# A change to a kernel

A Trainium2 kernel in raw Bass. Each change is traced through the code before it is run; then its result is given, and at the end why.

## The inputs

The reference program's inputs, by name, type and shape:

~~~text
L0_attn_x: float32 [1, 1024, 256]
L0_attn_wq: float32 [256, 256]
L0_attn_wk: float32 [256, 256]
L0_attn_wv: float32 [256, 256]
L0_attn_wo: float32 [256, 256]
L0_ffn_gate_weight: float32 [64, 256]
L0_ffn_w_gate: float32 [64, 256, 96]
L0_ffn_w_up: float32 [64, 256, 96]
L0_ffn_w_down: float32 [64, 96, 256]
~~~

## The kernel

This version passes the check below. Parts that the changes do not touch are left out, as marked.

~~~python
import math
from contextlib import ExitStack
import concourse.bass as bass
from concourse import mybir
F32 = mybir.dt.float32
F32R = mybir.dt.float32r
BF16 = mybir.dt.bfloat16
I32 = mybir.dt.int32
U32 = mybir.dt.uint32
ALU = mybir.AluOpType
ACT = mybir.ActivationFunctionType
AX = mybir.AxisListType
P = 128
N = 1024
D = 256
NT = N // P
DC = D // P
H = 16
DK = D // H
HG = 4
G = H // HG
VW = 32
E = 64
K = 8
I = 96
ROW = 320
EXP, DEST, WGT = D, D + K, D + 2 * K
LROW = D + 3 * K
W_ROW = DC * 2 * I + D
MASKED = -1.0e30
# ... lines 31 to 34 left out
EG = 4
QUADS = E // EG
XT = P // EG
SPARE_TILES = (2,) + 7 * (1,) + 8 * (0,)
SPARES = [(q, s) for q in range(QUADS) for s in range(SPARE_TILES[q])]
CAP = P + XT * max(SPARE_TILES)
RING = 4
NB = 2 * EG
LEFT_QUADS = 16
LEFTS = EG * LEFT_QUADS
Q_ROW = EG * W_ROW + (EG + 1) * LROW
BOUNDED = "the tables are made with first slots clamped to PAIRS and experts to E - 1"
B_BANKS, PV_BANKS, A_BANKS = (0, 1, 2), (3, 4), (5, 6, 7)
T_BANKS, GU_BANKS, DOWN_BANKS, LATE_A_BANKS = (0, 1), (2, 3), (4, 5), (6, 7)
# ... lines 49 to 72 stand in the diff
    return P + XT * SPARE_TILES[q]
def a_units(i):
    width = (i + 1) * P
    return [(0, width)] if width <= 512 else [(0, 512), (512, width - 512)]
def key_tiles(c):
    return list(range((c + 1) * CT))
B_STEPS = [(g, c, kt) for g, c in BLOCKS for kt in key_tiles(c)]
def first_step(m):
    return B_STEPS.index(BLOCKS[m] + (0,))
def last_step(m):
    return first_step(m) + len(key_tiles(BLOCKS[m][1])) - 1
def queries(s):
    g, c, kt = B_STEPS[s]
    return max(kt * P - c * HALF, 0), HALF
def on_diagonal(s):
    g, c, kt = B_STEPS[s]
    return kt >= c * CT
# ... lines 90 to 112 stand in the diff
            here += [("sort", 0), ("sort", 1), ("sorted",)]
        if s == WEIGHT_STEP:
            here.append(("weights",))
        if s in TILE_STEPS:
# ... lines 117 to 131 left out
    def steps(first, end):
        for s in range(first, end + LAG):
            extra = others(s)
            if s < end:
# ... lines 136 to 146 stand in the diff
                        extra = extra[1:]
                order.extend(extra)
            else:
                order.append(("pv", s - LAG))
# ... lines 151 to 153 left out
    stream, late_stream = stream[:late], stream[late:]
# ... lines 155 to 162 left out
def expert_order(late_stream):
    order = [("begin",), ("T", "tile", 0), ("T", "tile", 1)]
    order += [("T", "spare", i) for i in range(SPARE_TILES[0])]
    for n in range(E + DOWN_LAG):
        q, j = divmod(n, EG)
        if n < E:
            order.append(("GU", n))
        if n + 2 < E:
            order.append(("T", "tile", n + 2))
        if j == 2:
# ... lines 173 to 180 stand in the diff
            order += [("D", "spare", i) for i in range(spares_until(q - 1), spares_until(q))]
    assert not late_stream
    order.append(("leftovers",))
# ... lines 184 to 187 left out
def build(nc, x, cos, sin, w_in, w_out, w_gu, w_down, out):
    ctx = ExitStack()
    with ctx:
        def sb(name, shape, dt=F32):
            return ctx.enter_context(nc.sbuf_tensor(name, shape, dt))
        def sem(name):
            return ctx.enter_context(nc.semaphore(name))
# ... lines 195 to 201 stand in the diff
        rows = sb("rows", [P, NT, ROW])
# ... lines 203 to 213 stand in the diff
        stats = sb("stats", [P, NT, 6])
        moments = sb("moments", [P, NT, 2])
        rstd = sb("rstd", [P, NT])
# ... lines 217 to 233 stand in the diff
        att = sb("att", [P, NT, D])
        logits = sb("logits", [P, NT, E])
        top_v = sb("top_v", [P, NT, K])
# ... lines 237 to 278 left out
        steps_i = sb("steps_i", [P, 1], I32)
        def part_of(flat, n, width, rows_=P):
# ... lines 281 to 288 stand in the diff
            sizes = {n: d for n, d in zip("abcd", dims)}
            return flat[:, first:first + math.prod(dims)].rearrange(f"p ({names}) -> p {names}", **sizes)
        xgT = region(probs_flat, 0, 2, EG, DC * CAP).rearrange("p o j (c n) -> p o j c n", c=DC)
# ... lines 292 to 305 left out
        def front_sb(name, shape, dt=F32):
            return front.enter_context(nc.sbuf_tensor(name, shape, dt))
        cos_sb = front_sb("cos_sb", [P, NT, DK])
        sin_sb = front_sb("sin_sb", [P, NT, DK])
        w_in_sb = front_sb("w_in_sb", [P, DC, WIN])
# ... lines 311 to 323 stand in the diff
        def spare_rows(i):
            q, s = SPARES[i]
# ... lines 326 to 331 left out
        ps = ctx.enter_context(nc.psum_tensor("ps", [P, 8, 512], F32))
# ... lines 333 to 335 left out
        s_rope_tab = sem("rope_tables_loaded")
        s_const = sem("constants_ready")
# ... lines 338 to 345 stand in the diff
        s_ident = sem("identity_ready")
        s_xn = sem("rows_normalised")
# ... lines 348 to 351 left out
        s_vlog = sem("v_and_logits_out")
# ... lines 353 to 369 stand in the diff
        s_chosen = sem("chosen_ready")
# ... lines 371 to 397 left out
        s_turn = sem("tile_may_be_written")
# ... lines 399 to 405 stand in the diff
        a_no = {unit: n for n, unit in enumerate(a_order)}
        first_expert, last_expert = order.index(("begin",)), order.index(("leftovers",))
        early_units = sum(unit in a_no for unit in order[:first_expert])
# ... lines 409 to 426 left out
        def of_quad(numbers, q):
            if q < 0:
# ... lines 429 to 437 stand in the diff
        block = ctx.enter_context(nc.Block())
        @block.sync
        def _(sp):
            xv = x.rearrange("(t p) d -> t p d", p=P)
            w_in_rows = w_in.rearrange("(c p) n -> p c n", p=P)
            for t in range(NT):
                sp.dma_start(x_sb[:, t, :], xv[t]).then_inc(s_x[t], 16)
                if t == 1:
# ... lines 446 to 520 stand in the diff
                    min_val=0, max_val=PAIRS, skip_runtime_bounds_check_because=BOUNDED)
                return v
            def load_rows(q, v):
# ... lines 524 to 527 left out
                for j in range(EG):
                    sp.dma_start(xg[b][:, j, :], slots[bass.ds(v[2 * j], P), 0:LROW]).then_inc(s_xg[b], 16)
                    for i in range(spares_until(q), spares_until(q + 1)):
                        first = P + XT * SPARES[i][1]
                        sp.dma_start(spare_rows(i)[j * XT:(j + 1) * XT, :],
                                     slots[first:PAIRS + CAP, :][bass.ds(v[2 * j], XT), 0:LROW]).then_inc(s_xg[b], 16)
# ... lines 534 to 544 left out
            def load_quad(q):
                v = quad_values(q)
                load_rows(q, v)
# ... lines 548 to 562 stand in the diff
            place_negmax(3, 1)
            def left_loads(s):
                b = QUADS % RING
# ... lines 566 to 568 left out
                sp.wait_ge(s_meta, QUADS - RING + 1)
                if isinstance(s, int):
                    sp.wait_ge(s_dn, of_quad(d_no, QUADS - RING))
# ... lines 572 to 587 left out
            for u in range(NB):
                done = 16 * (E // NB)
# ... lines 590 to 594 left out
            for t in range(NT):
                if t < CT:
                    sp.wait_ge(s_ad, a_no[("out", t)] + 1)
                else:
                    sp.wait_ge(s_added, t - CT + 1)
# ... lines 600 to 602 left out
        def _(pool):
            chained = [0]
            def link(ins):
                chained[0] += 1
                ins.then_inc(s_pchain, 1)
                pool.wait_ge(s_pchain, chained[0])
            link(pool.memset(ident[:, :], 0.0))
            pool.affine_select(out=ident[:, :], in_=ident[:, :], compare_op=ALU.not_equal, fill=1.0, base=0,
                               pattern=[[-1, P]], channel_multiplier=1).then_inc(s_ident, 1)
            pool.memset(zero[:, :], 0.0).then_inc(s_zero, 1)
# ... lines 613 to 636 stand in the diff
                    pool.affine_select(out=mask_qk[:, :], in_=mask_qk[:, :], compare_op=ALU.is_ge, fill=MASKED,
                                       base=HALF - P, pattern=[[-1, HALF]], channel_multiplier=1).then_inc(s_const, 1)
                if n == 4:
                    pool.iota(rows[:, :, DEST:DEST + K], [[K * P, NT], [1, K]], base=0, channel_multiplier=K,
                              allow_small_or_imprecise_dtypes=True).then_inc(s_const, 1)
                    pool.iota(part[:, :], [[0, 1]], base=0, channel_multiplier=1,
                              allow_small_or_imprecise_dtypes=True).then_inc(s_const, 1)
                if n == 6:
                    pool.iota(trash[:, :, 0:EG], [[EG * P, 2], [P, EG]], base=PAIRS, channel_multiplier=1,
                              allow_small_or_imprecise_dtypes=True).then_inc(s_const, 1)
                    pool.iota(trash[:, :, EG], [[P, 2]], base=PAIRS + NB * P, channel_multiplier=1,
                              allow_small_or_imprecise_dtypes=True).then_inc(s_const, 1)
                if n == 6:
                    pool.iota(numbers[:, :], [[1, E]], base=0, channel_multiplier=0,
                              allow_small_or_imprecise_dtypes=True).then_inc(s_const, 1)
                    pool.memset(caps[:, 0:EG], float(cap(0))).then_inc(s_const, 1)
                    wide = EG * sum(n > 0 for n in SPARE_TILES)
                    link(pool.memset(caps[:, EG:wide], float(P + XT)))
                    pool.memset(caps[:, wide:E], float(P)).then_inc(s_const, 1)
# ... lines 656 to 687 stand in the diff
                q, j = divmod(n, EG)
# ... lines 689 to 704 left out
            def left(s):
                for j in range(EG):
                    pool.wait_ge(s_meta, s + QUADS + 1)
                    pool.wait_ge(s_y, s * EG + TILES + j + 1)
                    pool.sem_inc(s_turn, 1)
                    pool.indirect_dma_start(y_all[:, :], bass.IndirectOffsetOnAxis(ap=dst_left[:, j:j + 1], axis=0),
                                            y_sb[:, j, :], None).then_inc(s_wr[j], 16)
            with pool.If(more >= 1):
                left(0)
                with pool.If(more >= 2):
# ... lines 715 to 731 stand in the diff
                               ps[:, t % 2, 0:DC * P].rearrange("p (c n) -> p c n", n=P), ACT.Copy).then_inc(s_xTe, 1)
            def v_out(t):
# ... lines 734 to 753 stand in the diff
                    act.wait_ge(s_pv, s - P_SLOTS + 1)
                lo, hi = queries(s)
                n = s * HG + j
                act.wait_ge(s_bp, n + 1)
                act.activation(probs[:, s % P_SLOTS, j, lo:hi], ps[:, B_BANKS[n % len(B_BANKS)], lo:hi],
                               ACT.Exp, scale=DK ** -0.5).then_inc(s_be, 1)
            def att_out(m):
                act.wait_ge(s_pv, last_step(m) + 1)
                if m >= 2:
                    act.wait_ge(s_ap, a_no[("post", m - 2)] + 1)
                act.activation(att_raw[:, m % 2, :], ps[:, PV_BANKS[m % 2], :], ACT.Copy).then_inc(s_acc, 1)
# ... lines 765 to 830 left out
                elif unit[0] == "D" and unit[1] == "tile":
# ... lines 832 to 852 left out
        def _(pe):
# ... lines 854 to 868 left out
            def project_v(t):
                if t >= 2:
                    pe.wait_ge(s_vlog, t - 1)
                else:
                    pe.wait_ge(s_xTe, NT)
                for c in range(DC):
                    last = pe.matmul(ps[:, t % 2, 0:WIN - 2 * D], xnT[:, c, t * P:(t + 1) * P],
                                     w_in_sb[:, c, 2 * D:WIN], start=(c == 0), stop=(c == DC - 1))
# ... lines 877 to 887 stand in the diff
            pe.wait_ge(s_wqk, 16)
            for t in range(NT):
                if t + 1 < NT:
                    x_transpose(t + 1)
                project(t)
# ... lines 893 to 917 stand in the diff
                if c == 1:
                    pe.wait_ge(s_mx, g + 1)
                else:
                    pe.wait_ge(s_ad, a_no[("max", g, CT - 1, HG - 1, 0)] + 1)
                pe.transpose(bank[0:HG * CT, 0:P], mx[:, g % 2, c, :, :].rearrange("p h i -> p (h i)"),
                             ident[:, :]).then_inc(s_ap, 1)
            def total():
                bank = a_free(("total",))
# ... lines 926 to 931 left out
            def sorted_columns():
                bank = a_free(("sorted",))
# ... lines 934 to 936 left out
            def ranks():
                bank = a_free(("ranks",))
# ... lines 939 to 943 left out
            def scores(s, j):
                g, c, kt = B_STEPS[s]
# ... lines 946 to 968 stand in the diff
                    last = pe.matmul(ps[VW * j:VW * (j + 1), PV_BANKS[m % 2], lo:hi], v_aug[:, kt, g * HG + j, :],
                                     probs[:, s % P_SLOTS, j, lo:hi], start=(kt == 0), stop=True, skip_group_check=True)
                last.then_inc(s_pv, 1)
            def post(m):
                if m == EARLY_BLOCKS - 1:
                    pe.wait_ge(s_y, pe_more * EG + TILES)
                bank = a_free(("post", m))
# ... lines 976 to 979 left out
            def spread_columns():
                bank = a_free(("table",))
# ... lines 982 to 984 left out
            def att_transpose(t):
                bank = a_free(("att", t))
# ... lines 987 to 990 left out
            def out_project(t):
                bank = a_free(("out", t))
# ... lines 993 to 997 left out
            def att_transpose_first():
                bank = a_free(("att_first",))
# ... lines 1000 to 1002 left out
            def project_first(t):
# ... lines 1004 to 1006 left out
                pe.matmul(last_out(t), attT[:, 0, t * P:(t + 1) * P], w_out_sb[:, 0, :], start=True, stop=False,
                          skip_group_check=True)
            def att_transpose_second():
                bank = a_free(("att_second",))
# ... lines 1011 to 1014 left out
            def project_second(t):
                pe.wait_ge(s_ad, a_no[("att_second",)] + 1)
                pe.matmul(last_out(t), attT[:, 1, t * P:(t + 1) * P], w_out_sb[:, 1, :], start=False, stop=True,
                          skip_group_check=True).then_inc(s_last, 1)
# ... lines 1019 to 1037 left out
            def tile_gate_up(n):
# ... lines 1039 to 1041 left out
                ready = max([t_no["tile", n]] + [t_no["spare", i] for i in range(spares_until(q), spares_until(q + 1))])
# ... lines 1043 to 1048 left out
            def tile_down(kind, n):
# ... lines 1050 to 1060 left out
                for j in range(EG):
                    last = pe.matmul(ps[j * XT:(j + 1) * XT, DOWN_BANKS[number % 2], 0:D],
                                     hh[:, (EG * q + j) % NB, P + s * XT:P + (s + 1) * XT],
                                     w_all[q % RING][0:I, j, DC * 2 * I:W_ROW], start=True, stop=True,
                                     skip_group_check=True)
# ... lines 1066 to 1099 left out
        def _(dve):
            chained = [0]
            def link(ins):
# ... lines 1103 to 1109 stand in the diff
                link(dve.bn_aggr(moments[:, t, :], stats[:, t, :]))
                dve.tensor_scalar(var_eps[:, t:t + 1], moments[:, t, 1:2], EPS, None, ALU.add).then_inc(s_var, 1)
            def normalise(t):
                dve.wait_ge(s_rstd, sum(t >= border for border in LN_BATCHES))
                dve.tensor_scalar(rows[:, t, 0:D], x_sb[:, t, :], moments[:, t, 0:1], rstd[:, t:t + 1],
                                  ALU.subtract, ALU.mult).then_inc(s_xn, 1)
            def rotate(t):
                dve.wait_ge(s_proj, t + 1)
                if t >= 2:
                    dve.wait_ge(s_rot, t - 1)
                heads = 2 * D // DK
                qk = ps[:, 2 + t % 2, :].rearrange("p (h c) -> p h c", c=DK)
                def table(tab):
                    return tab[:, t, :].rearrange("p (a c) -> p a c", a=1).to_broadcast([P, heads, DK])
                dve.tensor_tensor(rope_c[:, t % 2, :].rearrange("p (h c) -> p h c", c=DK), qk, table(cos_sb),
                                  ALU.mult).then_inc(s_rope, 1)
# ... lines 1126 to 1136 stand in the diff
                    for first in range(t + 1):
                        normalise(first)
            normalise(LN_BATCHES[1])
            dve.wait_ge(s_rope_tab, 32)
            for t in range(NT):
                rotate(t)
# ... lines 1143 to 1150 stand in the diff
            def choose(t):
                if t == 0:
                    dve.wait_ge(s_vlog, NT)
# ... lines 1154 to 1159 left out
                if t + 1 == NT:
# ... lines 1161 to 1163 left out
                    dve.tensor_tensor(top_d[:, :, :], top_v[:, :, :], top_v[:, :, 0:1].to_broadcast([P, NT, K]),
                                      ALU.subtract).then_inc(s_d, 1)
# ... lines 1166 to 1267 left out
            def tables():
                dve.wait_ge(s_ap, a_no[("table",)] + 1)
                bank = a_bank(("table",))
# ... lines 1271 to 1279 left out
            def use_max(g, i, j, u):
                unit = ("max", g, i, j, u)
                lo, width = a_units(i)[u]
                bank = a_bank(unit)[:, 0:width]
                dve.wait_ge(s_ap, a_no[unit] + 1)
                if lo + width == (i + 1) * P:
                    dve.tensor_tensor_reduce(bank, bank, mask_qk[:, HALF - width:HALF], 1.0, TAKEN, ALU.add, ALU.max,
                                             mx[:, g % 2, i // CT, j, i % CT:i % CT + 1]).then_inc(s_ad, 1)
                else:
                    dve.reduce_max(mx_low[:, g % 2, j, i % CT:i % CT + 1], bank, AX.X).then_inc(s_ad, 1)
# ... lines 1290 to 1292 left out
                                      ALU.max).then_inc(s_mx, 1)
            def use_neg(g, c):
# ... lines 1295 to 1303 stand in the diff
                g, q = BLOCKS[m]
                unit = ("post", m)
                dve.wait_ge(s_ap, a_no[unit] + 1)
                bank = a_bank(unit).rearrange("p (t h c) -> p t h c", h=HG, c=VW)
                link(dve.reciprocal(rec[:, :, :].rearrange("p t (h a) -> p t h a", a=1), bank[:, :, :, DK:DK + 1]))
                dve.tensor_tensor(
# ... lines 1310 to 1312 left out
                    ALU.mult).then_inc(s_att, 1)
                dve.wait_ge(s_att, m + 1)
                dve.sem_inc(s_ad, 1)
# ... lines 1316 to 1341 left out
            def destinations(rows_of, first, count, exp, k):
                here = slice(first, first + count)
# ... lines 1344 to 1352 left out
            def meta(q, k):
                b = q % RING
                count = EG + SPARE_TILES[q]
# ... lines 1356 to 1432 left out
            use = {"choose": choose, "total": use_total, "ranks": use_ranks, "weights": weights, "tiles": tiles,
                   "att": use_att, "out": use_out, "att_first": lambda: use_att_half(0),
                   "att_second": lambda: use_att_half(1), "last": add_last, "table": tables, "max": use_max, "neg": use_neg, "post": use_post,
                   "hidden": tile_hidden, "leftovers": leftovers, "sum": add_results, "sort": sort, "sorted": use_sorted}
# ... lines 1437 to 1465 left out
~~~

## The check

Each version is built for the chip and then run in the instruction-level simulator with its race detector on. The run must end, and the outputs must be finite and agree with the reference within bounds. A version can fail by a data race, a semaphore race, a deadlock, NaN or inf, wrong values, a read of memory that it has not written, or a refusal by the build. The simulator fills memory that was never written with NaN and refuses most reads of bytes that still belong to an earlier tile. The race detector takes semaphore waits and drains, with what follows from them, as order. Queue order serves between TensorE's matmuls and transposes, except in the row-tile case below; on another engine it does not order a compute instruction's write after an earlier compute instruction's read, whatever the distance. It also counts as data races, when nothing orders them, two engines on one PSUM bank and 32-partition quadrant, reads included; two matmuls from different row tiles of one tiling mode into one bank and quadrant; and two Pool instructions in which different Q7 cores both read or both write the same 16 partitions, the cores being counted from each operand's start partition. A wait on an engine's compute instruction covers its earlier compute instructions. Most reads of SBUF or PSUM bytes last written under another tensor's name are refused, padding included.

## Change 1, to the kernel above

~~~diff
--- before.py
+++ after.py
@@ -49,24 +49,20 @@
 HALF = N // 2
 CT = NT // 2
 BLOCKS = ((0, 0), (1, 0), (2, 0), (0, 1), (1, 1), (2, 1), (3, 0), (3, 1))
-AHEAD = 24
+AHEAD = 26
 NEG_LAG = 2
-EARLY_V = 4
 LAG = 2
 DOWN_LAG = 2
 P_SLOTS = 4
-CHOOSE_STEP, RANK_STEP, WEIGHT_STEP, SCATTER_STEP = 1, 9, 10, 11
-SORT_STEP = 12
-SCATTER_UNITS = 84
-TILE_STEPS = (16, 18, 20, 21, 22, 24)
+RANK_STEP, WEIGHT_STEP, SCATTER_STEP, SORT_STEP = 0, 1, 2, 4
+SCATTER_UNITS = 100
+TILE_STEPS = (8, 10, 12, 13, 14, 16)
 EARLY_BLOCKS = 6
 SUM_STEPS = (40, 42, 43, 45, 46, 47, 48, 49)
 NEGMAX_QUADS = (10,)
+SUM_LAG = 2
 LATE_POST_STEP, POST_STEP, OUT_STEP = 38, 43, 45
-STAGE_DMAS = 5
-HEAD_ROWS = 4 * DK
-MAX_ROWS = HEAD_ROWS + 2
-SLOTS = 3
+SLOT_ROWS = VW
 def spares_until(q):
     return sum(SPARE_TILES[:max(q, 0)])
 def cap(q):
@@ -90,23 +86,26 @@
 def attention_order():
     stream = []
     for m, (g, c) in enumerate(BLOCKS):
-        units = [("max", g, i, j, u) for i in range(c * CT, (c + 1) * CT) for j in range(HG)
-                 for u in range(len(a_units(i)))]
+        units = [("max", g, i, j, u) for i in range(c * CT, (c + 1) * CT) for u in range(len(a_units(i)))
+                 for j in range(HG)]
         lag = 0 if m == 1 else NEG_LAG
         if m:
             units.insert(lag, ("neg",) + BLOCKS[m - 1])
         stream += units
     stream.append(("neg",) + BLOCKS[-1])
+    first = stream.index(("neg",) + BLOCKS[0]) + 1
+    for t in range(NT):
+        stream.insert(first + t, ("choose", t))
+    for t in range(NT):
+        stream.insert(3 * t + 2, ("v", t))
     order, taken = [], 0
     def ahead(count):
         nonlocal taken
-        while stream and (taken < count or stream[0][0] == "neg"):
+        while stream and (taken < count or stream[0][0] != "max"):
             order.append(stream.pop(0))
             taken += order[-1][0] == "max"
     def others(s):
         here = []
-        if CHOOSE_STEP <= s < CHOOSE_STEP + NT:
-            here.append(("choose", s - CHOOSE_STEP))
         if s == RANK_STEP:
             here += [("total",), ("ranks",)]
         if s == SORT_STEP:
@@ -136,11 +135,8 @@
                 for j in range(HG):
                     n = s * HG + j
                     ahead(AHEAD + n + min(max(n - 32, 0) // 1, 16))
-                    if n == 0:
-                        for t in range(EARLY_V, NT):
-                            order.insert(3 * (t - EARLY_V) + 2, ("v", t))
                     order.append(("b", s, j))
-                    if j == 1 and s >= first + LAG:
+                    if j == HG - 1 and s >= first + LAG:
                         order.append(("pv", s - LAG))
                     if j % 2 == 1 or s == end - 1:
                         order.extend(extra[:1])
@@ -173,8 +169,9 @@
             order += [("T", "spare", i) for i in range(spares_until(q + 1), spares_until(q + 2))]
         if n < E:
             order.append(("hidden", n))
-            order += late_stream[:1]
-            late_stream = late_stream[1:]
+            if n % 2 == 0:
+                order += late_stream[:2]
+                late_stream = late_stream[2:]
         if n >= DOWN_LAG:
             order.append(("D", "tile", n - DOWN_LAG))
         if j == 1 and q:
@@ -195,7 +192,6 @@
         def dram(name, shape, dt=F32):
             return nc.dram_tensor(name, shape, dt).ap()
         WIN = 3 * D + E
-        qk_parts = dram("qk_parts", [2 * D, 2, N])
         slots = dram("slots", [PAIRS + CAP, ROW])
         y_all = dram("y_all", [PAIRS + (NB + 2) * P, D])
         x_sb = sb("x_sb", [P, NT, D])
@@ -203,11 +199,9 @@
         w_out_sb = sb("w_out_sb", [P, DC, D])
         ident = sb("ident", [P, P])
         ones = sb("ones", [P, P])
-        ident_b = sb("ident_b", [P, P], BF16)
         ones_b = sb("ones_b", [P, P], BF16)
         zero_b = sb("zero_b", [P, P], BF16)
         before_b = sb("before_b", [P, P], BF16)
-        mask_kq = sb("mask_kq", [P, P], BF16)
         mask_qk = sb("mask_qk", [P, 512], BF16)
         zero = sb("zero", [P, ROW])
         part = sb("part", [P, 1])
@@ -217,17 +211,12 @@
         var_eps = sb("var_eps", [P, NT])
         minus_half = sb("minus_half", [P, NT])
         v_aug = sb("v_aug", [P, NT, H, VW])
-        qz = [sb("qz0", [P, 2, HG, HALF], F32R)]
-        kz = [sb("kz0", [P, 2, HG, HALF], F32R)]
-        second = ExitStack()
-        qz.append(second.enter_context(nc.sbuf_tensor("qz1", [P, 2, HG, HALF], F32R)))
-        kz.append(second.enter_context(nc.sbuf_tensor("kz1", [P, 2, HG, HALF], F32R)))
-        second.close()
-        ring = [sb("tile_bufs", [P, 2 * 2 * HG * HALF])]
+        qT = sb("qT", [P, G, N])
+        kT = sb("kT", [P, G, N])
+        ring = [sb("tile_bufs", [P, max(RING // 2 * Q_ROW, EG * K * D)])]
         mx = sb("mx", [P, 2, 2, HG, CT])
         mx_low = sb("mx_low", [P, 2, HG, CT])
-        neg_hi = sb("neg_hi", [HG * CT, 2, 2, P], F32R)
-        neg_lo = sb("neg_lo", [HG * CT, 2, 2, P], F32R)
+        neg = sb("neg", [HG * CT, 2, 2, P])
         probs = sb("probs", [P, P_SLOTS, HG, HALF])
         att_raw = sb("att_raw", [P, 2, HALF])
         rec = sb("rec", [P, 4, HG])
@@ -281,8 +270,6 @@
             return flat[0:rows_, n * width:(n + 1) * width]
         att_flat = att[:, :, :].rearrange("p t d -> p (t d)")
         probs_flat = probs[:, :, :, :].rearrange("p a h n -> p (a h n)")
-        part_hi = probs_flat[:, 0:4 * N].rearrange("p (b n) -> p b n", n=N).bitcast(F32R)
-        part_lo = probs_flat[:, 4 * N:8 * N].rearrange("p (b n) -> p b n", n=N).bitcast(F32R)
         attT = rows[:, :, :].rearrange("p t r -> p (t r)")[:, 0:DC * N].rearrange("p (c n) -> p c n", c=DC)
         def region(flat, first, *dims):
             names = " ".join("abcd"[:len(dims)])
@@ -311,13 +298,9 @@
         xnT = front_sb("xnT", [P, DC, N])
         rope_c = front_sb("rope_c", [P, 2, 2 * D])
         rope_s = front_sb("rope_s", [P, 2, 2 * D])
-        qk_rot = front_sb("qk_rot", [P, 2, 2 * D])
+        qk_rot = front_sb("qk_rot", [P, 2, 2 * H, SLOT_ROWS])
         front.close()
-        third = ExitStack()
-        qz.append(third.enter_context(nc.sbuf_tensor("qz2", [P, 2, HG, HALF], F32R)))
-        kz.append(third.enter_context(nc.sbuf_tensor("kz2", [P, 2, HG, HALF], F32R)))
-        third.close()
-        ring.append(sb("tile_bufs_b", [P, 2 * 2 * HG * HALF]))
+        ring.append(sb("tile_bufs_b", [P, max(RING // 2 * Q_ROW, EG * K * D)]))
         quads = [ring[b // 2][:, b % 2 * Q_ROW:(b % 2 + 1) * Q_ROW] for b in range(RING)]
         w_all = [region(q, 0, EG, W_ROW) for q in quads]
         xg = [region(q, EG * W_ROW, EG + 1, LROW) for q in quads]
@@ -338,8 +321,6 @@
         s_pchain = sem("pool_chain")
         s_vchain = sem("vector_chain")
         s_zero = sem("zeros_ready")
-        s_blank = [sem(f"spare_rows_zeroed{b}") for b in range(SLOTS)]
-        s_clear = [sem(f"ones_and_zeros_placed{b}") for b in range(SLOTS)]
         s_zeroed = sem("spare_slots_zeroed")
         s_var = sem("variances_ready")
         s_rstd = sem("rstd_ready")
@@ -353,17 +334,17 @@
         s_rope = sem("rope_products")
         s_rot = sem("qk_rotated")
         s_qkT = sem("qk_transposed")
-        s_hi = sem("hi_ready")
-        s_lo = sem("lo_ready")
-        s_parts = [sem(f"parts_stored{n}") for n in ("_of_first_group", "", "_of_second_half")]
-        s_staged = [[sem(f"heads_staged{b}{c}") for c in range(2)] for b in range(SLOTS)]
+        s_pad = sem("head_rows_padded")
+        s_qT = sem("queries_ready")
+        s_kT = sem("keys_ready")
         s_ap = sem("a_unit_made")
         s_ad = sem("a_unit_used")
         s_mx = sem("maxima_ready")
         s_neg = sem("negmax_ready")
-        s_negd = [[sem(f"negmax_placed{b}{c}") for c in range(2)] for b in range(SLOTS)]
+        s_negd = [sem(f"negmax_placed{m}") for m in range(len(BLOCKS))]
         s_bp = sem("scores_made")
         s_be = sem("probs_ready")
+        s_sel = sem("future_keys_zeroed")
         s_pv = sem("pv_done")
         s_acc = sem("att_out")
         s_att = sem("att_normalised")
@@ -399,7 +380,7 @@
         s_last = sem("last_tiles_projected")
         s_added = sem("last_tiles_added")
         s_out = sem("stored")
-        CONSTS = 14
+        CONSTS = 12
         order = attention_order()
         a_order = [unit for unit in order if unit[0] in ("max", "neg", "total", "ranks", "sorted", "table", "post", "att", "out",
                                                          "att_first", "att_second")]
@@ -429,9 +410,8 @@
                 return 0
             return 1 + max([numbers["tile", n] for n in range(EG * q, EG * (q + 1))]
                            + [numbers["spare", i] for i in range(spares_until(q), spares_until(q + 1))])
-        def head_rows(tile, g, j, tile_no, rows_):
-            c, t = divmod(tile_no, CT)
-            return tile[g % SLOTS][0:rows_, c, j, t * P:(t + 1) * P]
+        def head(tile, g, j, first, width):
+            return tile[j * SLOT_ROWS:(j + 1) * SLOT_ROWS, g, first:first + width]
         assert [a_no["att_first",] - a_no["out", t] for t in (CT - 2, CT - 1)] == [2, 1]
         def last_out(t):
             return ps[:, out_banks[t - CT], 0:D]
@@ -446,75 +426,17 @@
                     sp.dma_start(w_in_sb[:, :, 0:2 * D], w_in_rows[:, :, 0:2 * D]).then_inc(s_wqk, 16)
             sp.dma_start(w_in_sb[:, :, 2 * D:WIN], w_in_rows[:, :, 2 * D:WIN]).then_inc(s_w, 16)
             sp.dma_start(w_out_sb[:, :, :], w_out.rearrange("(c p) n -> p c n", p=P)).then_inc(s_w, 16)
-            def clear_max_rows(b):
-                sp.dma_start(qz[b][HEAD_ROWS:MAX_ROWS].bitcast(F32).rearrange("p c h (a n) -> p (c h a) n", n=2 * P),
-                             zero[HEAD_ROWS:MAX_ROWS, 0:2 * P].rearrange("p (a n) -> p a n", a=1)
-                             .to_broadcast([2, HG * CT, 2 * P])).then_inc(s_clear[b], 16)
-            def set_ones(b):
-                sp.wait_ge(s_blank[b], 2)
-                sp.dma_start(kz[b][HEAD_ROWS:MAX_ROWS].bitcast(F32).rearrange("p c h (a n) -> p (c h a) n", n=P),
-                             ones[HEAD_ROWS:MAX_ROWS, :].rearrange("p (a n) -> p a n", a=1)
-                             .to_broadcast([2, HG * NT, P])).then_inc(s_clear[b], 16)
             def zero_spare_slots():
                 for r in range(0, CAP, XT):
                     sp.dma_start(slots[PAIRS + r:PAIRS + r + XT, :], zero[0:XT, :]).then_inc(s_zeroed, 16)
-            def store_parts(c, p0, p1, b0, step, done):
-                n = slice(c * HALF, (c + 1) * HALF)
-                for w, (tile, ready) in enumerate(((part_hi, s_hi), (part_lo, s_lo))):
-                    sp.wait_ge(ready, (c + 1) * CT)
-                    sp.dma_start(qk_parts[:, w, n].rearrange("(b p) n -> p b n", p=P)[p0:p1, b0::step],
-                                 tile[p0:p1, b0::step, n].bitcast(F32)).then_inc(done, 16)
-            def stage_k(g, c):
-                f, n = D + g * HG * DK, slice(c * HALF, (c + 1) * HALF)
-                parts = qk_parts[f:f + HG * DK, :, n]
-                for r, step, src in ((0, 1, parts), (32, 2, parts[:, 1:2]), (33, 2, parts[:, 0:1])):
-                    sp.dma_start(kz[g % SLOTS][r:r // 32 * 32 + 32:step, c, :, :].bitcast(F32),
-                                 src.rearrange("(j f) w n -> (f w) j n", j=HG)).then_inc(s_staged[g % SLOTS][c], 16)
-            def stage_q(g, c):
-                f, n = g * HG * DK, slice(c * HALF, (c + 1) * HALF)
-                for r in (0, 32):
-                    sp.dma_start(qz[g % SLOTS][r:r + 2 * DK, c, :, :].bitcast(F32),
-                                 qk_parts[f:f + HG * DK, :, n].rearrange("(j f) w n -> (f w) j n", j=HG),
-                                 ).then_inc(s_staged[g % SLOTS][c], 16)
-            def stage(g, c):
-                stage_k(g, c)
-                stage_q(g, c)
             def place_negmax(g, c):
                 sp.wait_ge(s_neg, BLOCKS.index((g, c)) + 1)
-                sp.wait_ge(s_clear[g % SLOTS], 16 * (1 + g // SLOTS))
-                for r, src in ((HEAD_ROWS, neg_hi), (HEAD_ROWS + 1, neg_lo)):
-                    sp.dma_start(qz[g % SLOTS][r:r + 1, c, :, :].bitcast(F32).rearrange("o h (i q) -> o (h i) q", q=P),
-                                 src[:, g % 2, c, :].bitcast(F32)).then_inc(s_negd[g % SLOTS][c], 16)
-            sp.wait_ge(s_zero, 2)
-            store_parts(0, 0, HEAD_ROWS, 0, 2, s_parts[0])
-            sp.wait_ge(s_parts[0], 32)
-            stage(0, 0)
-            set_ones(0)
-            store_parts(0, HEAD_ROWS, P, 0, 2, s_parts[1])
-            store_parts(0, 0, P, 1, 2, s_parts[1])
-            sp.wait_ge(s_parts[1], 64)
-            stage(1, 0)
-            store_parts(1, 0, P, 0, 1, s_parts[2])
-            set_ones(1)
-            place_negmax(0, 0)
-            sp.wait_ge(s_parts[2], 32)
-            stage(0, 1)
-            sp.wait_ge(s_vlog, NT)
-            sp.wait_ge(s_rot, NT)
-            set_ones(2)
-            stage(2, 0)
-            place_negmax(1, 0)
-            stage(1, 1)
-            stage(2, 1)
-            place_negmax(2, 0)
+                sp.dma_start(qT[DK::SLOT_ROWS, g, c * HALF:(c + 1) * HALF],
+                             neg[:, g % 2, c, :]).then_inc(s_negd[BLOCKS.index((g, c))], 16)
+            sp.wait_ge(s_zero, 1)
             zero_spare_slots()
-            place_negmax(0, 1)
-            place_negmax(1, 1)
-            sp.wait_ge(s_bp, HG * (last_step(BLOCKS.index((0, 1))) + 1))
-            clear_max_rows(0)
-            stage(3, 0)
-            stage(3, 1)
-            place_negmax(2, 1)
+            for g, c in BLOCKS[:EARLY_BLOCKS]:
+                place_negmax(g, c)
             def quad_values(q):
                 _, v = nc.values_load_multi_w_load_instructions(
                     main_row[0:1, 2 * q * EG:2 * (q + 1) * EG], engines=[mybir.EngineType.SP],
@@ -548,15 +470,16 @@
                 load_weights(q, v)
             sp.wait_ge(s_table, 2)
             more = sp.value_load(steps_i[0:1, 0:1], min_val=0, max_val=LEFT_QUADS)
-            sp.wait_ge(s_bp, HG * (last_step(BLOCKS.index((1, 1))) + 1))
-            for q in range(2):
+            for q in range(RING):
+                if q == RING // 2:
+                    sp.wait_ge(s_vlog, NT)
+                    sp.wait_ge(s_qkT, NT)
                 load_weights(q, quad_values(q))
             sp.wait_ge(s_zeroed, 16 * (CAP // XT))
             sp.wait_ge(s_scat, 16 * NT * K)
-            for q in range(2):
+            for q in range(RING):
                 load_rows(q, quad_values(q))
-            sp.wait_ge(s_bp, HG * (last_step(BLOCKS.index((2, 1))) + 1))
-            for q in range(2, QUADS):
+            for q in range(RING, QUADS):
                 load_quad(q)
                 if q == NEGMAX_QUADS[0]:
                     place_negmax(3, 0)
@@ -613,24 +536,19 @@
             pool.memset(ones[:, :], 1.0).then_inc(s_zero, 1)
             link(pool.memset(minus_half[:, :], -0.5))
             pool.memset(rows[:, :, LROW:ROW], 0.0).then_inc(s_zero, 1)
+            link(pool.memset(qk_rot[:, :, :, DK:SLOT_ROWS], 0.0))
+            pool.memset(qk_rot[:, :, H:2 * H, DK:DK + 1], 1.0).then_inc(s_pad, 1)
             for lo, hi in zip(LN_BATCHES, LN_BATCHES[1:]):
                 pool.wait_ge(s_var, hi)
                 pool.tensor_tensor(rstd[:, lo:hi], var_eps[:, lo:hi], minus_half[:, lo:hi], ALU.pow).then_inc(s_rstd, 1)
             pool.wait_ge(s_rstd, len(LN_BATCHES) - 1)
             def constants(n):
                 if n == 0:
-                    link(pool.memset(ident_b[:, :], 0.0))
-                    pool.affine_select(out=ident_b[:, :], in_=ident_b[:, :], compare_op=ALU.not_equal, fill=1.0, base=0,
-                                       pattern=[[-1, P]], channel_multiplier=1).then_inc(s_const, 1)
                     pool.memset(ones_b[:, :], 1.0).then_inc(s_const, 1)
                     pool.memset(zero_b[:, :], 0.0).then_inc(s_const, 1)
                 if n == 1:
                     link(pool.memset(before_b[:, :], 1.0))
                     pool.affine_select(out=before_b[:, :], in_=before_b[:, :], compare_op=ALU.is_gt, fill=0.0, base=0,
-                                       pattern=[[1, P]], channel_multiplier=-1).then_inc(s_const, 1)
-                if n == 2:
-                    link(pool.memset(mask_kq[:, :], 0.0))
-                    pool.affine_select(out=mask_kq[:, :], in_=mask_kq[:, :], compare_op=ALU.is_ge, fill=MASKED, base=0,
                                        pattern=[[1, P]], channel_multiplier=-1).then_inc(s_const, 1)
                 if n == 3:
                     link(pool.memset(mask_qk[:, :], 0.0))
@@ -656,32 +574,38 @@
                 if n == 5:
                     link(pool.memset(v_aug[:, :, :, DK:VW], 0.0))
                     pool.memset(v_aug[:, :, :, DK:DK + 1], 1.0).then_inc(s_const, 1)
+            def by_head(flat):
+                return flat.rearrange("p (h c) -> p h c", c=DK)
             for t in range(NT):
                 pool.wait_ge(s_rope, 3 * (t + 1))
                 if t >= 2:
                     pool.wait_ge(s_qkT, t - 1)
-                pool.tensor_tensor(qk_rot[:, t % 2, :], rope_c[:, t % 2, :], rope_s[:, t % 2, :],
+                pool.tensor_tensor(qk_rot[:, t % 2, :, 0:DK], by_head(rope_c[:, t % 2, :]), by_head(rope_s[:, t % 2, :]),
                                    ALU.add).then_inc(s_rot, 1)
                 constants(t)
-            pool.wait_ge(s_rot, NT)
-            pool.wait_ge(s_const, CONSTS)
-            for b in range(1, SLOTS):
-                if b == SLOTS - 1:
-                    pool.wait_ge(s_vlog, NT)
-                    pool.wait_ge(s_qkT, NT)
-                for tile in (qz, kz):
-                    link(pool.memset(tile[b][HEAD_ROWS:P].bitcast(F32), 0.0))
-                    pool.sem_inc(s_blank[b], 1)
             def scatter(t, k):
                 pool.indirect_dma_start(slots[:, :], bass.IndirectOffsetOnAxis(ap=slot_i[:, t, k:k + 1], axis=0),
                                         rows[:, t, :], None).then_inc(s_scat, 16)
+            def select(s):
+                lo, hi = queries(s)
+                diagonal = probs[:, s % P_SLOTS, :, lo:lo + P]
+                pool.wait_ge(s_be, HG * (s + 1))
+                pool.affine_select(out=diagonal, in_=diagonal, compare_op=ALU.is_ge, fill=0.0, base=0,
+                                   pattern=[[0, HG], [1, P]], channel_multiplier=-1).then_inc(s_sel, 1)
             pairs = [(t, k) for t in range(NT) for k in range(K)]
+            for s in range(SCATTER_STEP):
+                select(s)
             pool.wait_ge(s_route, 1)
             pool.wait_ge(s_zero, 3)
             pool.wait_ge(s_sloti, 1)
-            for n, (t, k) in enumerate(pairs):
-                pool.wait_ge(s_be, HG * SCATTER_STEP + 1 + SCATTER_UNITS * n // len(pairs))
-                scatter(t, k)
+            units = [HG * SCATTER_STEP + 1 + SCATTER_UNITS * n // len(pairs) for n in range(len(pairs))]
+            for s in range(SCATTER_STEP, first_step(EARLY_BLOCKS)):
+                for n in range(HG * s + 1, HG * s + HG + 1):
+                    for t, k in pairs[units.index(n):units.index(n) + units.count(n)] if n in units else []:
+                        pool.wait_ge(s_be, n)
+                        scatter(t, k)
+                if on_diagonal(s):
+                    select(s)
             pool.wait_ge(s_table, 2)
             more = pool.value_load(steps_i[0:1, 0:1], min_val=0, max_val=LEFT_QUADS)
             def write(n):
@@ -715,17 +639,22 @@
                     with pool.Fori(1, LEFT_QUADS) as s:
                         with pool.If(s < more):
                             left(s)
-            for t in range(NT):
+            def add_residual(t):
                 pool.wait_ge(s_sum, t + 1)
                 pool.tensor_tensor(x_sb[:, t, :], x_sb[:, t, :], y_in[t][:, 0, :], ALU.add).then_inc(s_xy, 1)
+            added = 0
+            for s in range(first_step(EARLY_BLOCKS), len(B_STEPS)):
+                while added < NT and SUM_STEPS[added] <= s - SUM_LAG:
+                    add_residual(added)
+                    added += 1
+                if on_diagonal(s):
+                    select(s)
+            for t in range(added, NT):
+                add_residual(t)
         @block.scalar
         def _(act):
             act.dma_start(cos_sb[:, :, :], cos).then_inc(s_rope_tab, 16)
             act.dma_start(sin_sb[:, :, :], sin).then_inc(s_rope_tab, 16)
-            act.wait_ge(s_zero, 1)
-            act.activation(qz[0][HEAD_ROWS:P].rearrange("p c h n -> p (c h n)"),
-                           zero[HEAD_ROWS:P, 0:1].to_broadcast([P - HEAD_ROWS, 2 * HG * HALF]),
-                           ACT.Copy).then_inc(s_blank[0], 1)
             def xT_out(t):
                 act.wait_ge(s_xT, t + 1)
                 act.activation(xnT[:, :, t * P:(t + 1) * P],
@@ -734,20 +663,18 @@
                 act.wait_ge(s_projv, t + 1)
                 act.activation(v_aug[:, t, :, 0:DK], ps[:, t % 2, 0:D].rearrange("p (h c) -> p h c", c=DK), ACT.Copy)
                 act.activation(logits[:, t, :], ps[:, t % 2, D:D + E], ACT.Copy).then_inc(s_vlog, 1)
-            def hi_out(t):
+            def q_out(t):
                 act.wait_ge(s_qkT, t + 1)
-                act.activation(part_hi[:, :, t * P:(t + 1) * P], ps[:, 6 + t % 2, :].rearrange("p (b n) -> p b n", n=P),
-                               ACT.Copy).then_inc(s_hi, 1)
+                act.activation(qT[:, :, t * P:(t + 1) * P], ps[:, 4 + t % 2, :].rearrange("p (g n) -> p g n", n=P),
+                               ACT.Copy).then_inc(s_qT, 1)
             xT_out(0)
             for t in range(NT):
                 if t + 1 < NT:
                     xT_out(t + 1)
                 if t >= 1:
-                    hi_out(t - 1)
-            v_out(0)
-            v_out(1)
-            hi_out(NT - 1)
-            for t in range(2, NT):
+                    q_out(t - 1)
+            q_out(NT - 1)
+            for t in range(NT):
                 v_out(t)
             def exps(s, j):
                 if s >= P_SLOTS and j == 0:
@@ -877,11 +804,14 @@
                 last.then_inc(s_projv, 1)
             def qk_transpose(t):
                 pe.wait_ge(s_rot, t + 1)
+                if t == 0:
+                    pe.wait_ge(s_pad, 1)
                 if t >= 2:
-                    pe.wait_ge(s_lo, t - 1)
-                for b in range(4):
-                    last = pe.transpose(ps[:, 6 + t % 2, b * P:(b + 1) * P], qk_rot[:, t % 2, b * P:(b + 1) * P],
-                                        ident[:, :])
+                    pe.wait_ge(s_qT, t - 1)
+                    pe.wait_ge(s_kT, t - 1)
+                for g in range(2 * G):
+                    last = pe.transpose(ps[:, 4 + 2 * (g // G) + t % 2, g % G * P:(g % G + 1) * P],
+                                        qk_rot[:, t % 2, g * HG:(g + 1) * HG, :].rearrange("p h c -> p (h c)"), ident[:, :])
                 last.then_inc(s_qkT, 1)
             pe.wait_ge(s_ident, 1)
             x_transpose(0)
@@ -893,25 +823,18 @@
                 if t >= 1:
                     qk_transpose(t - 1)
             pe.wait_ge(s_w, 32)
-            project_v(0)
-            project_v(1)
             qk_transpose(NT - 1)
-            for t in range(2, EARLY_V):
-                project_v(t)
             pe.wait_ge(s_const, CONSTS)
-            pe.wait_ge(s_lo, NT)
+            pe.wait_ge(s_qT, NT)
+            pe.wait_ge(s_kT, NT)
             def a_free(unit):
                 if a_before[a_no[unit]] >= 0:
                     pe.wait_ge(s_ad, a_before[a_no[unit]] + 1)
                 return a_bank(unit)
             def max_scores(g, i, j, u):
                 lo, width = a_units(i)[u]
-                if (i % CT, j, u) == (0, 0, 0):
-                    pe.wait_ge(s_staged[g % SLOTS][i // CT], 16 * STAGE_DMAS * (g // SLOTS + 1))
-                    pe.wait_ge(s_blank[g % SLOTS], 2)
-                    pe.wait_ge(s_clear[g % SLOTS], 16 * (1 + g // SLOTS))
                 bank = a_free(("max", g, i, j, u))
-                pe.matmul(bank[:, 0:width], head_rows(qz, g, j, i, P), kz[g % SLOTS][0:P, lo // HALF, j, 0:width],
+                pe.matmul(bank[:, 0:width], head(qT, g, j, i * P, P), head(kT, g, j, lo, width),
                           start=True, stop=True).then_inc(s_ap, 1)
             def neg_transpose(g, c):
                 bank = a_free(("neg", g, c))
@@ -946,23 +869,22 @@
                 lo, hi = queries(s)
                 n = s * HG + j
                 if j == 0 and kt == 0:
-                    pe.wait_ge(s_negd[g % SLOTS][c], 32 * (g // SLOTS + 1))
+                    pe.wait_ge(s_negd[BLOCKS.index((g, c))], 16)
                 if n == 0:
                     pe.wait_ge(s_vlog, NT)
                 if n >= len(B_BANKS):
                     pe.wait_ge(s_be, n - len(B_BANKS) + 1)
                 bank = ps[:, B_BANKS[n % len(B_BANKS)], :]
-                last = pe.matmul(bank[:, lo:hi], head_rows(kz, g, j, kt, P), qz[g % SLOTS][0:P, c, j, lo:hi],
+                last = pe.matmul(bank[:, lo:hi], head(kT, g, j, kt * P, P), head(qT, g, j, c * HALF + lo, hi - lo),
                                  start=True, stop=True, skip_group_check=True)
-                if on_diagonal(s):
-                    last = pe.matmul(bank[:, lo:lo + P], ident_b[:, :], mask_kq[:, :], start=False, stop=True,
-                                     skip_group_check=True)
                 last.then_inc(s_bp, 1)
             def pv(s):
                 g, c, kt = B_STEPS[s]
                 m = BLOCKS.index((g, c))
                 lo, hi = queries(s)
                 pe.wait_ge(s_be, HG * (s + 1))
+                if on_diagonal(s):
+                    pe.wait_ge(s_sel, sum(on_diagonal(r) for r in range(s + 1)))
                 if kt == 0 and m >= 2:
                     pe.wait_ge(s_acc, m - 1)
                 for j in range(HG):
@@ -1103,7 +1025,6 @@
                 chained[0] += 1
                 ins.then_inc(s_vchain, 1)
                 dve.wait_ge(s_vchain, chained[0])
-            dve.memset(kz[0][HEAD_ROWS:P].bitcast(F32), 0.0).then_inc(s_blank[0], 1)
             def measure(t):
                 dve.wait_ge(s_x[t], 16)
                 link(dve.bn_stats(stats[:, t, :], x_sb[:, t, :]))
@@ -1126,11 +1047,10 @@
                 for odd in range(2):
                     dve.tensor_tensor(rope_s[:, t % 2, :].rearrange("p (h c) -> p h c", c=DK)[:, :, odd::2],
                                       qk[:, :, 1 - odd::2], table(sin_sb)[:, :, odd::2], ALU.mult).then_inc(s_rope, 1)
-            def lo_out(t):
-                dve.wait_ge(s_hi, t + 1)
-                n = slice(t * P, (t + 1) * P)
-                dve.tensor_tensor(part_lo[:, :, n], ps[:, 6 + t % 2, :].rearrange("p (b n) -> p b n", n=P),
-                                  part_hi[:, :, n].bitcast(F32), ALU.subtract).then_inc(s_lo, 1)
+            def k_out(t):
+                dve.wait_ge(s_qkT, t + 1)
+                dve.tensor_copy(kT[:, :, t * P:(t + 1) * P],
+                                ps[:, 6 + t % 2, :].rearrange("p (g n) -> p g n", n=P)).then_inc(s_kT, 1)
             for t in range(NT):
                 measure(t)
                 if t == LN_BATCHES[1] - 1:
@@ -1143,8 +1063,8 @@
                 if t + LN_BATCHES[1] + 1 < NT:
                     normalise(t + LN_BATCHES[1] + 1)
                 if t >= 1:
-                    lo_out(t - 1)
-            lo_out(NT - 1)
+                    k_out(t - 1)
+            k_out(NT - 1)
             dve.wait_ge(s_const, CONSTS)
             def top(t):
                 dve.max(top_v[:, t, :], logits[:, t, :]).then_inc(s_top, 1)
@@ -1295,9 +1215,7 @@
                 unit = ("neg", g, c)
                 dve.wait_ge(s_ap, a_no[unit] + 1)
                 bank = a_bank(unit)[0:HG * CT, 0:P]
-                link(dve.tensor_scalar(neg_hi[:, g % 2, c, :], bank, -1.0, None, ALU.mult))
-                dve.scalar_tensor_tensor(neg_lo[:, g % 2, c, :], bank, -1.0, neg_hi[:, g % 2, c, :].bitcast(F32),
-                                         ALU.mult, ALU.subtract).then_inc(s_neg, 1)
+                dve.tensor_scalar(neg[:, g % 2, c, :], bank, -1.0, None, ALU.mult).then_inc(s_neg, 1)
                 dve.wait_ge(s_neg, BLOCKS.index((g, c)) + 1)
                 dve.sem_inc(s_ad, 1)
             def use_post(m):
~~~

### Trace

1. Hunks in diff order.
 - Constants: `AHEAD`, step numbers and `SCATTER_UNITS` move. `SUM_LAG` and `SLOT_ROWS` are new; the staging constants go.
 - `attention_order`: max units run i, u, j; "choose" and all "v" units enter the stream; `pv` moves to j = 3.
 - `expert_order`: two late units at each even n.
 - Buffers: `qz`, `kz`, `ident_b`, `mask_kq`, `neg_hi`, `neg_lo`, `part_*` and `qk_parts` go. `qT`, `kT`, `neg` and a padded `qk_rot` come.
 - Semaphores: `s_pad`, `s_qT`, `s_kT`, `s_sel` and one `s_negd` per block; `CONSTS` is 12.
 - SP: staging goes; negmax DMAs go into `qT`; all four ring quads load early.
 - Pool: pad memsets, `select`, interleaved scatter, interleaved residual adds.
 - ACT: `q_out`; PE: four-bank `qk_transpose`, 32-row matmuls; DVE: `k_out`, a single `neg`.

2. `CONSTS`. The increments on `s_const` are: n=0 two, n=1 one, n=3 one, n=4 two, n=5 one, n=6 two iotas plus numbers plus two caps, five in all. The sum is 12, which matches.

3. Space. `qT` and `kT` are 4*1024*4 = 16,384 B each, which equals `qz0` and `kz0`. Each ring half is max(2*3960, 8192) floats = 32,768 B, as before. Printed front tensors: 512 + 512 + 6656 + 8192 + 4096 + 4096 + 8192 = 32,256 B, below the 32,768 B of `tile_bufs_b` laid over them. `neg` saves 2 KiB. No growth is seen.

4. Pads. Is every column of the transpose input written? Columns 16 to 31 of each head get 0.0 through `link`, then column 16 of heads 16 to 31 gets 1.0 with `s_pad`. Columns 0 to 15 come from the Pool add with `s_rot`. PE waits for `s_rot` and, at t=0, `s_pad`. For t>=2 Pool waits `s_qkT, t - 1` before reusing a half. Row 16 of each 32-row slot is then 0 in `qT` and 1 in `kT`; rows 17 to 31 are zero.

5. Banks in the prologue. `4 + 2 * (g // G) + t % 2` gives 4/5 for queries and 6/7 for keys. ACT reads 4/5, DVE reads 6/7, and PE at t>=2 waits for both `s_qT` and `s_kT` at t-1. `project` uses 2/3, and x transposes and V use 0/1. Before attention PE waits both at NT, so banks 4 to 7 are free. The first score waits `s_vlog, NT`, which frees 0 and 1.

6. Row tiles. Head j is now at partitions 32j, so its matmuls run on row tile j. Do two row tiles meet in one bank? Scores n and n+3 share a bank, but PE first waits `s_be, n - len(B_BANKS) + 1`, and that exp waited for `s_bp`. Max units wait for `s_ad` of the bank's former unit through `a_free`. The PSUM page of the Trainium skill leaves such synchronisation to software, and here a semaphore supplies it.

7. Stream. Sixteen maxima with V units between, v7 at index 23 after the sixteenth maximum, then neg(0,0), eight chooses, then block 1. `ahead` takes every non-max entry at the head. `choose(0)` waits `s_vlog, NT`, which needs PE's V units; those stand earlier, and ACT runs `v_out` before any exp. No cycle closes.

8. Does each neg precede its scores? Maxima count 16 per c=0 block and 32 per c=1 block. neg(1,0) stands after 34; at n=16 the count is 42. neg(0,1) stands after 82; at n=48 it is 26+48+16 = 90. neg(2,1) stands after 144; at n=112 `ahead` asks for 154. All precede.
 With i, u, j order the last c=0 unit is still (3, 3, 0), which `neg_transpose` names, and the last c=1 unit is still (7, 3, 1). The condition on `s_mx` is left out.

9. Reuse of `neg[:, g % 2, c]`. neg(2,0) falls after 50 maxima, at about n=25, when PE has passed `s_negd[0]` at n=0. neg(2,1) is past n=100, after the wait for block 3 at n=48. DVE's write waits on that PE transpose, so the earlier DMA has landed.

10. The negmax DMA. `qT[DK::SLOT_ROWS, ...]` is partitions 16, 48, 80, 112 by 512; the source is 16 by 128. Both hold 2048 elements, in the same (head, tile, query) order. Is the shape difference refused? The earlier DMA paired [1, 16, 128] with [16, 128], so equal rank was not demanded; beyond that the Trainium skill does not say, and this stays a small risk. The write touches only half c of group g, whose maxima are already consumed, and scores wait for all 16.

11. Causal mask. The scores are exponentiated unmasked, then `select` zeroes where q - k < 0: pattern [1, P], multiplier -1, partition = key. The block `lo:lo + P` is the diagonal one. Future scores minus a causal maximum, times 0.25, would need a gap beyond 350 to overflow; normalised rows make that unlikely.

12. `s_sel`. Pool selects steps 0 and 1, then diagonal steps 2 to 35, then diagonal steps 36 to 47, each once and in order. PE waits for the matching count. Slot reuse: exp(s) waits `s_pv` of s-4, and that pv waited for select(s-4). The Pool read, Pool write and later ACT write are ordered. All selects start at partition 0, so each Q7 core keeps its own partitions.

13. Can Pool block? After select(1) it waits for `s_route` and `s_sloti`. select(2) is first needed by pv(2), placed in step 4. Ranks and weights stand in steps 0 and 1, before that on every engine; their inner waits are left out. Scatter units run 9, 10, 12, ... up to 9+98 = 107, inside 9 to 144, each found once.

14. Late adds. add 0 comes at s=42, add 1 at 44, add 2 at 45, add 3 at 47, each two steps after its sum. Steps 40 to 43 are not diagonal. select(45) is needed by pv(45) at step 47, and sum 2 stands at 43. Could an "out" unit wait for `s_xy` too early? Adds 2 and 3 follow select(44) and select(46), so an out placed before those scores could lock, if PE then has to wait for a later `s_ad` before those scores; the placement of outs is left out, `OUT_STEP` = 45 being all that is printed. This is the second open risk.

15. Ring loads. Quads 0 and 1 use `tile_bufs`, no longer shared with attention operands. Quads 2 and 3 lie over the front; SP waits `s_vlog, NT` (last reads of `xnT` and `w_in_sb`) and `s_qkT, NT` (last of `qk_rot`, hence rope tables). `zero_spare_slots` needs only `zero`, the first `s_zero` increment.

16. Late stream. Two per even n gives 64 places, as before; entry 19 still falls at n=18, so `place_negmax(3, 0)` after quad 10 finds it done.

17. Weighing: no fault is established. The riskiest new access is Pool's in-place write of `probs` between ACT and PE, closed by `pe.wait_ge(s_sel, sum(on_diagonal(r) for r in range(s + 1)))`. The remaining doubts are the DMA shape pair and the late adds against the outs. A pass is forecast.

Verdict before the run: it passes the check (chance of passing: 72 in 100).

### Result

The version passed the check. It also gave the right result on a Trainium2 chip.

## Why change 1 passed

A near version failed with a data race:

~~~text
RaceCondition: Single-core race (core 0)
WRITE(tile_bufs_b) without proper synchronization with prior op WRITE(tile_bufs_b) that updates tile_rows2 to 336, but this WRITE only waited on tile_rows2 >= 320. Both are SDMA packets (numbered per (queue, engine) ring, over the whole run, in the order their producers registered them): prior is packets on HWDGE queue of SP (qSPDynamicHW) engines 0,1,2,3,4,5,6,7,8,9,10,11,12,13,14,15 (#187 on engine 0); current is packets on HWDGE queue of SP (qSPDynamicHW) engines 0,1,2,3,4,5,6,7,8,9,10,11,12,13,14,15 (#203 on engine 0): same ring (engine 0), but no packet from #187 up to (not including) #20 [cut]
[cut]
~~~

From that version to this one:

~~~diff
--- before.py
+++ after.py
@@ -50,5 +50,5 @@
 CT = NT // 2
 BLOCKS = ((0, 0), (1, 0), (2, 0), (0, 1), (1, 1), (2, 1), (3, 0), (3, 1))
-AHEAD = 24
+AHEAD = 26
 NEG_LAG = 2
 LAG = 2
@@ -87,6 +87,6 @@
     stream = []
     for m, (g, c) in enumerate(BLOCKS):
-        units = [("max", g, i, j, u) for i in range(c * CT, (c + 1) * CT) for j in range(HG)
-                 for u in range(len(a_units(i)))]
+        units = [("max", g, i, j, u) for i in range(c * CT, (c + 1) * CT) for u in range(len(a_units(i)))
+                 for j in range(HG)]
         lag = 0 if m == 1 else NEG_LAG
         if m:
@@ -137,5 +137,5 @@
                     ahead(AHEAD + n + min(max(n - 32, 0) // 1, 16))
                     order.append(("b", s, j))
-                    if j == 1 and s >= first + LAG:
+                    if j == HG - 1 and s >= first + LAG:
                         order.append(("pv", s - LAG))
                     if j % 2 == 1 or s == end - 1:
@@ -170,6 +170,7 @@
         if n < E:
             order.append(("hidden", n))
-            order += late_stream[:1]
-            late_stream = late_stream[1:]
+            if n % 2 == 0:
+                order += late_stream[:2]
+                late_stream = late_stream[2:]
         if n >= DOWN_LAG:
             order.append(("D", "tile", n - DOWN_LAG))
@@ -480,6 +481,4 @@
                 load_rows(q, quad_values(q))
             for q in range(RING, QUADS):
-                load_quad(q)
-            for q in range(2, QUADS):
                 load_quad(q)
                 if q == NEGMAX_QUADS[0]:
~~~

The easiest place to break was the ring of loaded quads: each slot must be filled once per quad, after its former contents are consumed. The passing code loads quads 0 to 3 first, then runs one loop, `for q in range(RING, QUADS):`, so 4 to 15 follow once each.

The near version ran that loop and then `for q in range(2, QUADS):`, loading 2 to 15 a second time. Its message reports a write to `tile_bufs_b` against an earlier write that takes `tile_rows2` to 336, while only 320 had been waited for.

By `SPARE_TILES`, quads 2, 6, 10 and 14 bring 8, 8, 4 and 4 row DMAs. Twenty of them make 320, so 336 is the first row load of quad 14. The later write is likely the repeated load of quad 2; the message does not name it. Its slot-reuse waits are left out. `of_quad` returns 0 for a negative quad, so a wait counted from q would likely add nothing there.

The rule comes from the check and the message: two of SP's DMA writes to the same bytes need a semaphore wait between them. The Trainium skill's DMA page agrees that sharing an engine or queue does not order two DMAs. The near version on a chip: not run.

The trace in hindsight. The forecast was right. Step 15 came nearest: it closed the first four ring loads against attention and the front tensors, but did not check that each later quad is loaded once, where the near version broke. Steps 11 to 13, on the mask, `s_sel` and the scatter counts, hold on recount, as do the stream counts of step 8 for neg(1,0) and neg(0,1).

Step 9's "about n=25" recounts to n=24, and its conclusion stands.

The result settles step 10's doubt about the DMA shapes and step 14's about late adds against the outs. Steps 8, 13, 14 and 16 rested partly on left-out lines: the `s_mx` wait, inner waits of the ranks and weights, the placing of the outs, and the late-stream split.

To carry over. When a change preloads more slots of a DMA ring, list every quad number that the prologue and the following loops load, and check that each appears once and that a slot's next load waits for the use of the last.
